# A change to a kernel

A Trainium2 kernel in raw Bass. Each change is traced through the code before it is run; then its result is given, and at the end why.

## The inputs

From the reference program:

~~~python
kernel_name = 'mk_rec_standalone_d1_rec_r8_69cc1f'
_drawn_inputs = setup_inputs
def setup_inputs(seed: int=0):
    np.random.seed(seed)
    _w = jnp.asarray
    def _rec_inputs():
        import jax
        import jax.numpy as jnp
        _rk = jax.random.key(seed)
        r_bottom_output = -0.000185639 + 0.999941 * jax.random.normal(jax.random.fold_in(_rk, 1), (2048, 27, 128), jnp.float32)
        r_bottom_mlp_output = -1.39393e-06 + 0.999914 * jax.random.normal(jax.random.fold_in(_rk, 2), (2048, 128), jnp.float32)
        return (r_bottom_output, r_bottom_mlp_output)
    r_bottom_output, r_bottom_mlp_output = _rec_inputs()
    def _L0_rec_setup():
        import jax, jax.numpy as jnp
        import numpy as np
        B, F, D = (4096, 27, 128)
        NUM_PAIRS = F * (F - 1) // 2
        NUM_INTER = D + NUM_PAIRS + 1
        MLP_SIZES = [1024, 1024, 512, 256]
        OUT_DIM = 1
        _TRIL_I, _TRIL_J = np.tril_indices(F, -1)
        def _interact(bottom_output, bottom_mlp_output):
            dots = jnp.einsum('bfd,bgd->bfg', bottom_output, bottom_output)
            pairs = dots[:, _TRIL_I, _TRIL_J]
            pad = jnp.zeros((bottom_mlp_output.shape[0], 1), bottom_mlp_output.dtype)
            return jnp.concatenate([bottom_mlp_output, pairs, pad], axis=1)
        key = jax.random.key(seed)
        ks = jax.random.split(key, 16)
        inp = {'bottom_output': jax.random.normal(ks[0], (B, F, D), jnp.float32), 'bottom_mlp_output': jax.random.normal(ks[1], (B, D), jnp.float32)}
        dims = [NUM_INTER] + MLP_SIZES
        k = 2
        for li in range(len(MLP_SIZES)):
            fan_in, fan_out = (dims[li], dims[li + 1])
            w = jax.random.normal(ks[k], (fan_out, fan_in), jnp.float32) / np.sqrt(fan_in)
            if li == 0:
                w = w.at[:, -1].set(0.0)
            inp[f'w{li}'] = w
            inp[f'b{li}'] = jnp.zeros((fan_out,), jnp.float32)
            k += 1
        inp['w_out'] = jax.random.normal(ks[k], (OUT_DIM, MLP_SIZES[-1]), jnp.float32) / np.sqrt(MLP_SIZES[-1])
        inp['b_out'] = jnp.zeros((OUT_DIM,), jnp.float32)
        return inp
    _L0_rec_all = _L0_rec_setup()
    _L0_rec_in = {k: v for k, v in _L0_rec_all.items() if k in ('w0', 'b0', 'w1', 'b1', 'w2', 'b2', 'w3', 'b3', 'w_out', 'b_out')}
    del _L0_rec_all
    return {'r_bottom_output': r_bottom_output, 'r_bottom_mlp_output': r_bottom_mlp_output, 'L0_rec_w0': _L0_rec_in['w0'], 'L0_rec_b0': _L0_rec_in['b0'], 'L0_rec_w1': _L0_rec_in['w1'], 'L0_rec_b1': _L0_rec_in['b1'], 'L0_rec_w2': _L0_rec_in['w2'], 'L0_rec_b2': _L0_rec_in['b2'], 'L0_rec_w3': _L0_rec_in['w3'], 'L0_rec_b3': _L0_rec_in['b3'], 'L0_rec_w_out': _L0_rec_in['w_out'], 'L0_rec_b_out': _L0_rec_in['b_out']}
def setup_inputs(seed=0):
    import zlib
    import numpy as np
    out = dict(_drawn_inputs(seed))
    spreads = {'L0_rec_b0': (0.0, 0.8),
     'L0_rec_b1': (0.0, 0.8),
     'L0_rec_b2': (0.0, 0.761),
     'L0_rec_b3': (0.0, 0.678)}
    factors = {}
    for name, (base, spread) in spreads.items():
        noise = np.random.default_rng([zlib.crc32(name.encode()), seed]).standard_normal(out[name].shape)
        drawn = base * np.exp(spread * noise) if base else spread * noise
        out[name] = jnp.asarray(drawn.astype(out[name].dtype))
    for name, factor in factors.items():
        out[name] = (out[name] * factor).astype(out[name].dtype)
    return out
~~~

## The kernel

This version passes the check below.

~~~python
from contextlib import ExitStack
import concourse.bass as bass
from concourse import mybir
F32 = mybir.dt.float32
F32R = mybir.dt.float32r
ALU = mybir.AluOpType
ACT = mybir.ActivationFunctionType
BATCH, FEATS, DIM = 2048, 27, 128
PAIRS = FEATS * (FEATS - 1) // 2
LAYERS = [(DIM + PAIRS + 1, 1024), (1024, 1024), (1024, 512), (512, 256)]
P = 128
CHUNK = 256
CHUNKS = BATCH // CHUNK
GROUP = 4
RUN = CHUNK // GROUP
GROUP_ROWS = GROUP * FEATS
QUAD = 32
UNIT_GROUPS = 4
UNIT_COLS = UNIT_GROUPS * GROUP_ROWS
UNITS = RUN // UNIT_GROUPS
ROWS_RING = 4
K_TILES = [-(-k // P) for k, _ in LAYERS]
M_TILES = [m // P for _, m in LAYERS]
TILE0 = [sum(K_TILES[j] * M_TILES[j] for j in range(n)) for n in range(5)]
K_LAST = LAYERS[0][0] - 3 * P
W0_GROUPS = TILE0[1] // 4
W_GROUPS = TILE0[4] // 4 + 1
W1_HEAD, W0_ALL, SMALL = list(range(9, 17)), list(range(W0_GROUPS)), [W0_GROUPS]
W1_TAIL, W2_ALL, W3_ALL = list(range(17, 25)), list(range(25, 33)), list(range(33, 35))
ORDER = W1_HEAD + W0_ALL + SMALL + W3_ALL + W2_ALL + W1_TAIL
BETWEEN_UNITS, FIRST_BETWEEN = 8, 7
BEFORE_CHUNK = W_GROUPS - len(W1_TAIL)
W0_TURNED = ORDER.index(W0_ALL[-1]) + 1
assert W0_TURNED >= BETWEEN_UNITS
FIRST_SLOT = [sum(M_TILES[:n]) for n in range(4)]
SLOTS = sum(M_TILES)
LAST_LAYER = [(0, 0, 3), (1, 0, 2), (0, 3, 4), (1, 2, 4)]
ACC_RING, TURN_RING, GRAM_RING = 2, 2, 2
GRAM_BANKS = 2
XT_RING, XT_LAG = 4, 2
assert ACC_RING + TURN_RING + GRAM_RING * GRAM_BANKS == 8 and SLOTS % ACC_RING == 0
HOOK = 9
SKIPPED_HOOKS = 0
LOADS = [4]
def slot_of(layer, m):
    return FIRST_SLOT[layer] + m
BAND = [14 if f < 13 else 13 for f in range(FEATS - 1)]
BAND0 = [sum(BAND[:f]) for f in range(FEATS)]
assert BAND0[-1] == PAIRS
def band_pieces():
    out, q = [], 0
    while q < PAIRS:
        f = max(f for f in range(FEATS - 1) if BAND0[f] <= q)
        room = P - q % P
        k, whole = q - BAND0[f] + 1, 1
        n = min(BAND[f] + 1 - k, room)
        if k == 1 and n == BAND[f]:
            while f + whole < FEATS - 1 and BAND[f + whole] == n and (whole + 1) * n <= room:
                whole += 1
        out.append((f, whole, k, n, q))
        q += whole * n
    return out
PIECES = band_pieces()
def band_of_rows():
    out = []
    for a in range(1, FEATS):
        place = []
        for b in range(a):
            flat = min(x for x in (b * FEATS + a, a * FEATS + b) if 1 <= x % (FEATS + 1) <= BAND[x // (FEATS + 1)])
            place.append(BAND0[flat // (FEATS + 1)] + flat % (FEATS + 1) - 1)
        b = 0
        while b < a:
            n = 1
            while b + n < a and place[b + n] - place[b + n - 1] == (place[b + 1] - place[b]) > 0:
                n += 1
            out.append((a * (a - 1) // 2 + b, n, place[b], place[b + 1] - place[b] if n > 1 else 1))
            b += n
    return out
ROW_RUNS = band_of_rows()
assert sorted(q + i * d for _, n, q, d in ROW_RUNS for i in range(n)) == list(range(PAIRS))
def first_steps():
    steps = []
    for u in range(UNITS + XT_LAG):
        if u < UNITS:
            steps.append(("turn", u))
        if u >= XT_LAG:
            steps.append(("gram", u - XT_LAG))
        if 0 <= u - FIRST_BETWEEN < BETWEEN_UNITS:
            steps.append(("weights", u - FIRST_BETWEEN))
    steps += [("weights", n) for n in range(BETWEEN_UNITS, W0_TURNED)] + [("mlp",)]
    return steps + [("weights", n) for n in range(W0_TURNED, BEFORE_CHUNK)] + [("pairs",)]
def chunk_steps(gram, weights=False):
    steps, done, unit = [], 0, 0
    group = BEFORE_CHUNK - SKIPPED_HOOKS if weights else W_GROUPS
    def hook():
        nonlocal unit, group
        if group < W_GROUPS:
            if group >= BEFORE_CHUNK:
                steps.append(("weights", group))
            group += 1
        elif gram and unit < UNITS + XT_LAG:
            if unit < UNITS:
                steps.append(("turn", unit))
            if unit >= XT_LAG:
                steps.append(("gram", unit - XT_LAG))
            unit += 1
    for layer in range(3):
        for m in range(M_TILES[layer]):
            if (layer, m) == (2, 2) and gram:
                steps.append(("mlp",))
            k = 0
            while k < K_TILES[layer]:
                n = K_TILES[layer] - k
                if layer < 2:
                    n = min(n, (HOOK - done % HOOK) // 3)
                steps.append(("mm", layer, m, k, k + n))
                k += n
                done += 3 * n
                if layer < 2 and done % HOOK == 0:
                    hook()
            if layer == 0 and m == 0:
                steps.append(("out",))
    if gram:
        steps.append(("pairs",))
    steps += [("mm", 3, m, k0, k1) for m, k0, k1 in LAST_LAYER]
    return steps
def dlrm_program(nc, x, x_mlp, w0, b0, w1, b1, w2, b2, w3, b3, w_out, b_out, y):
    weights = [w0, w1, w2, w3]
    biases = [b0, b1, b2, b3]
    with ExitStack() as ctx:
        def sb(name, shape, dt=F32):
            return ctx.enter_context(nc.sbuf_tensor(name, shape, dt))
        def sem(name):
            return ctx.enter_context(nc.semaphore(name))
        def shared(*specs):
            with ExitStack() as inner:
                return [inner.enter_context(nc.sbuf_tensor(n, s, F32)) for n, s in specs]
        w_hi = sb("w_hi", [P, TILE0[4] * P], F32R)
        w_lo = sb("w_lo", [P, TILE0[4] * P], F32R)
        w0_ordered, = shared(("w0_ordered", [P, 8, PAIRS + 1]))
        x0 = sb("x0", [P, 4, 2, CHUNK], F32R)
        pairs = sb("pairs", [P, 3, CHUNK])
        h_full = sb("h_full", [P, 2, CHUNK])
        stage_pairs, _, stage_dense = shared(("stage_pairs", [P, 8, PAIRS + 1]), ("stage_gap", [P, 3 * 1024 - 8 * (PAIRS + 1)]),
                                             ("stage_dense", [P, 8, DIM]))
        stage_a, = shared(("stage_a", [P, 4, 1024]))
        h_a = sb("h_a", [P, 8, 2, CHUNK], F32R)
        stage_b, = shared(("stage_b", [P, 4, 1024]))
        h_b = sb("h_b", [P, 8, 2, CHUNK], F32R)
        stage_w3 = sb("stage_w3", [P, 2, 512])
        stage_small = sb("stage_small", [24, P])
        rows = sb("rows", [P, ROWS_RING, UNIT_GROUPS, DIM])
        mlp_rows = sb("mlp_rows", [P, 2, P])
        xt = sb("xt", [P, XT_RING, UNIT_GROUPS, 2, GROUP * QUAD], F32R)
        parts = sb("parts", [P, 2, 2, UNIT_GROUPS, QUAD])
        low_t = sb("low_t", [P, UNIT_GROUPS, QUAD])
        grams = sb("grams", [P, FEATS, RUN])
        ident = sb("ident", [P, P])
        y_row = sb("y_row", [1, CHUNK])
        small_t = sb("small_t", [P, 24])
        wout_hi = sb("wout_hi", [P, 2], F32R)
        wout_lo = sb("wout_lo", [P, 2], F32R)
        bout = sb("bout", [1, 1])
        acc = ctx.enter_context(nc.psum_tensor("acc", [P, ACC_RING, 512], F32))
        turned_ps = ctx.enter_context(nc.psum_tensor("turned_ps", [P, TURN_RING, 512], F32))
        gram_ps = ctx.enter_context(nc.psum_tensor("gram_ps", [P, GRAM_RING * GRAM_BANKS, 512], F32))
        small_loaded = sem("small_loaded")
        w0_loaded = sem("w0_loaded")
        w0_in_order = sem("w0_in_order")
        w0_dense_loaded = sem("w0_dense_loaded")
        w1_head_loaded = [sem(f"w1_head_loaded{i}") for i in range(2)]
        w1_tail_loaded = sem("w1_tail_loaded")
        w2_loaded = [sem(f"w2_loaded{i}") for i in range(2)]
        w3_loaded = sem("w3_loaded")
        rows_loaded = [sem(f"rows_loaded{i}") for i in range(ROWS_RING)]
        mlp_loaded = sem("mlp_loaded")
        ident_ready = sem("ident_ready")
        pairs_zeroed = sem("pairs_zeroed")
        xt_zeroed = sem("xt_zeroed")
        parts_zeroed = sem("parts_zeroed")
        w_turned = sem("w_turned")
        w_hi_done = sem("w_hi_done")
        w_done = sem("w_done")
        turned = sem("turned")
        xt_hi_done = sem("xt_hi_done")
        xt_done = sem("xt_done")
        gram_done = sem("gram_done")
        parts_done = sem("parts_done")
        low_turned = sem("low_turned")
        sum_done = sem("sum_done")
        grams_done = sem("grams_done")
        spilled = sem("spilled")
        gathered = sem("gathered")
        pairs_hi_done = sem("pairs_hi_done")
        pairs_done = sem("pairs_done")
        filled = sem("filled")
        drained = sem("drained")
        high_done = sem("high_done")
        split_done = sem("split_done")
        mlp_turned = sem("mlp_turned")
        mlp_hi_done = sem("mlp_hi_done")
        mlp_done = sem("mlp_done")
        out_filled = sem("out_filled")
        out_drained = sem("out_drained")
        y_stored = sem("y_stored")
        x_view = x.rearrange("(c u j s) f d -> c u (s f) j d", u=UNITS, j=UNIT_GROUPS, s=GROUP)
        mlp_view = x_mlp.rearrange("(c t p) d -> c p t d", t=2, p=P)
        y_view = y.rearrange("(c n) o -> c o n", n=CHUNK)
        blocks = nc.dram_tensor("blocks", (FEATS, FEATS, CHUNK), F32).ap()
        flat_blocks = blocks.rearrange("f g n -> (f g) n")
        def slot_count(c, slot):
            return c * SLOTS + slot + 1
        def acc_slot(slot):
            return acc[:, slot % ACC_RING, 0:CHUNK]
        mlp_bank = turned_ps[:, 0, 0:CHUNK]
        out_bank = turned_ps[0:1, 1, 0:CHUNK]
        def out_tile(layer, m):
            if layer == 1:
                return h_b, m
            return h_a, m + (4 if layer == 3 else 0)
        def in_tile(layer, k, part):
            kk = K_LAST if layer == 0 and k == 3 else P
            src = x0 if layer == 0 else h_b if layer == 2 else h_a
            return src[0:kk, k, part, :]
        def weight(part, layer, m, k):
            kk = K_LAST if layer == 0 and k == 3 else P
            t = TILE0[layer] + m * K_TILES[layer] + k
            return part[0:kk, t * P:(t + 1) * P]
        def weight_bank(n):
            if n < BETWEEN_UNITS:
                return acc[:, n % ACC_RING, :]
            return gram_ps[:, n % (GRAM_RING * GRAM_BANKS), :]
        def tile_of_group(g):
            return 4 * (g if g < W0_GROUPS else g - 1)
        def cols(ap):
            return ap.rearrange("p (s i) -> p s i", s=GROUP)
        def by_sample(ap):
            return ap.rearrange("p (i s) -> p s i", s=GROUP)
        block = ctx.enter_context(nc.Block())
        @block.sync
        def _(sp):
            def load_rows(d, u):
                if not (isinstance(d, int) and d == 0 and u < ROWS_RING):
                    sp.wait_ge(turned, d * UNITS + u + 1 - ROWS_RING)
                r = u % ROWS_RING
                sp.dma_start(rows[0:GROUP_ROWS, r], x_view[d, u]).then_inc(rows_loaded[r], 16)
            def load_weights(dst, w, m0, m1, loaded, k0=0, k1=None):
                sp.dma_start(dst, w.rearrange("(m p) k -> p m k", p=P)[:, m0:m1, k0:k1]).then_inc(loaded, 16)
            def spill(d):
                sp.wait_ge(grams_done, d * UNITS + UNITS)
                for s in range(GROUP):
                    sp.dma_start(blocks[:, :, s * RUN:(s + 1) * RUN],
                                 grams[QUAD * s:QUAD * s + FEATS, :, :]).then_inc(spilled, 16)
            def gather(d):
                sp.wait_ge(spilled, (d + 1) * GROUP * 16)
                if isinstance(d, int) and d == 0:
                    sp.wait_ge(pairs_zeroed, 1)
                for f, nf, k, nk, q in PIECES:
                    src = bass.AP(flat_blocks.tensor, ((FEATS + 1) * f + k) * CHUNK,
                                  [[(FEATS + 1) * CHUNK, nf], [CHUNK, nk], [1, CHUNK]])
                    sp.dma_start(pairs[q % P:q % P + nf * nk, q // P], src).then_inc(gathered, 16)
            def load_mlp(d):
                sp.dma_start(mlp_rows[:, :, :], mlp_view[d]).then_inc(mlp_loaded, 16)
            def store_y(c):
                sp.wait_ge(out_drained, c + 1)
                sp.dma_start(y_view[c], y_row[:, :]).then_inc(y_stored, 16)
            def chunk(c):
                sp.wait_ge(mlp_turned, c + 1)
                load_mlp(c + 1)
                for u in range(ROWS_RING, UNITS):
                    load_rows(c + 1, u)
                    if u == 7 and not (isinstance(c, int) and c == 0):
                        store_y(c - 1)
                spill(c + 1)
                gather(c + 1)
                if not (isinstance(c, int) and c == CHUNKS - 2):
                    for u in range(ROWS_RING):
                        load_rows(c + 2, u)
            for u in range(LOADS[0]):
                load_rows(0, u)
            load_weights(stage_pairs[:, :, :], w0, 0, 8, w0_loaded, k0=DIM)
            for u in range(LOADS[0], 8):
                load_rows(0, u)
            load_weights(stage_b[:, 0:2, :], w1, 0, 2, w1_head_loaded[0])
            for u in range(8, 10):
                load_rows(0, u)
            load_weights(stage_b[:, 2:4, :], w1, 2, 4, w1_head_loaded[1])
            load_rows(0, 10)
            load_mlp(0)
            load_rows(0, 11)
            load_weights(stage_dense[:, :, :], w0, 0, 8, w0_dense_loaded, k1=DIM)
            load_rows(0, 12)
            r = 0
            for b, m in zip(biases + [w_out], M_TILES + [2]):
                src = b.rearrange("o (m p) -> (o m) p", p=P) if b is w_out else b.rearrange("(m p) -> m p", p=P)
                sp.dma_start(stage_small[r:r + m, :], src).then_inc(small_loaded, 16)
                r += m
            sp.dma_start(bout[:, :], b_out.rearrange("(o n) -> o n", o=1)).then_inc(small_loaded, 16)
            load_rows(0, 13)
            load_weights(stage_w3[:, :, :], w3, 0, 2, w3_loaded)
            for u in range(14, UNITS):
                load_rows(0, u)
            sp.wait_ge(w0_in_order, 1)
            load_weights(stage_a[:, 0:3, :], w2, 0, 3, w2_loaded[0])
            sp.wait_ge(w_turned, ORDER.index(W1_HEAD[-1]) + 1)
            load_weights(stage_b[:, :, :], w1, 4, 8, w1_tail_loaded)
            spill(0)
            sp.wait_ge(w_turned, W0_TURNED)
            load_weights(stage_a[:, 3:4, :], w2, 3, 4, w2_loaded[1])
            gather(0)
            for u in range(ROWS_RING):
                load_rows(1, u)
            chunk(0)
            with sp.Fori(1, CHUNKS - 2) as c:
                chunk(c)
            chunk(CHUNKS - 2)
            store_y(CHUNKS - 2)
            store_y(CHUNKS - 1)
            sp.wait_ge(y_stored, 16 * CHUNKS)
        @block.gpsimd
        def _(pool):
            nc.gpsimd.memset(ident[:], 0.0).then_inc(ident_ready, 1)
            pool.wait_ge(ident_ready, 1)
            nc.gpsimd.affine_select(out=ident[:], in_=ident[:], compare_op=ALU.not_equal, fill=1.0, base=0,
                                    pattern=[[-1, P]], channel_multiplier=1).then_inc(ident_ready, 1)
            pool.wait_ge(w0_loaded, 16)
            for col, n, q, step in ROW_RUNS:
                nc.gpsimd.tensor_copy(w0_ordered[:, :, q:q + (n - 1) * step + 1:step], stage_pairs[:, :, col:col + n])
            nc.gpsimd.tensor_copy(w0_ordered[:, :, PAIRS:], stage_pairs[:, :, PAIRS:]).then_inc(w0_in_order, 1)
            pool.wait_ge(w_turned, W0_TURNED)
            nc.gpsimd.memset(pairs[:], 0.0).then_inc(pairs_zeroed, 1)
        @block.tensor
        def _(pe):
            def turn_weights(n):
                g, bank = ORDER[n], weight_bank(n)
                ring = ACC_RING if n < BETWEEN_UNITS else GRAM_RING * GRAM_BANKS
                if n - ring >= (0 if n < BETWEEN_UNITS else BETWEEN_UNITS):
                    pe.wait_ge(w_done, n + 1 - ring)
                elif n >= BETWEEN_UNITS:
                    pe.wait_ge(parts_done, UNITS)
                if g < W0_GROUPS:
                    if g == 0:
                        pe.wait_ge(w0_in_order, 1)
                        pe.wait_ge(w0_dense_loaded, 16)
                    for k in range(4):
                        kk = K_LAST if k == 3 else P
                        src = w0_ordered[:, g, (k - 1) * P:(k - 1) * P + kk] if k else stage_dense[:, g, :]
                        last = nc.tensor.transpose(bank[0:kk, k * P:(k + 1) * P], src, ident[:])
                elif g == W0_GROUPS:
                    pe.wait_ge(small_loaded, 6 * 16)
                    last = nc.tensor.transpose(bank[:, 0:24], stage_small[0:24, :], ident[0:24, 0:24])
                else:
                    m, part = (g - W0_GROUPS - 1) // 2, (g - W0_GROUPS - 1) % 2
                    src, loaded = [(stage_b[:, m % 4], w1_head_loaded[m % 4 // 2]), (stage_b[:, m % 4], w1_tail_loaded),
                                   (stage_a[:, m % 4], w2_loaded[m % 4 // 3]),
                                   (stage_w3.rearrange("p m k -> p (m k)"), w3_loaded)][m // 4]
                    if part == 0:
                        pe.wait_ge(loaded, 16)
                    for k in range(4):
                        at = (4 * part + k) * P
                        last = nc.tensor.transpose(bank[:, k * P:(k + 1) * P], src[:, at:at + P], ident[:])
                last.then_inc(w_turned, 1)
            def turn(d, u):
                r = u % ROWS_RING
                pe.wait_ge(rows_loaded[r], (d * (UNITS // ROWS_RING) + u // ROWS_RING + 1) * 16)
                if not (isinstance(d, int) and d == 0 and u < TURN_RING):
                    pe.wait_ge(xt_done, d * UNITS + u + 1 - TURN_RING)
                if u < 2 and not (isinstance(d, int) and d <= u):
                    pe.wait_ge(mlp_done if u == 0 else out_drained, d - u)
                for j in range(UNIT_GROUPS):
                    last = nc.tensor.transpose(turned_ps[:, u % TURN_RING, j * GROUP_ROWS:(j + 1) * GROUP_ROWS],
                                               rows[0:GROUP_ROWS, r, j, :],
                                               ident[0:GROUP_ROWS, 0:GROUP_ROWS])
                last.then_inc(turned, 1)
            def gram(d, u):
                pe.wait_ge(xt_done, d * UNITS + u + 1)
                if isinstance(d, int) and d == 1 and u == 0:
                    pe.wait_ge(w_done, W_GROUPS)
                if not (isinstance(d, int) and d == 0 and u < GRAM_RING):
                    pe.wait_ge(parts_done, d * UNITS + u + 1 - GRAM_RING)
                for j in range(UNIT_GROUPS):
                    at = j % 2 * 2 * P
                    last = nc.tensor.matmul(gram_ps[:, u % GRAM_RING * GRAM_BANKS + j // 2, at:at + 2 * P], xt[:, u % XT_RING, j, 0, :],
                                            xt[:, u % XT_RING, j].rearrange("p h n -> p (h n)"), start=True, stop=True)
                last.then_inc(gram_done, 1)
            def turn_mlp(d):
                pe.wait_ge(mlp_loaded, (d + 1) * 16)
                pe.wait_ge(xt_done, (d + 1) * UNITS)
                for t in range(2):
                    last = nc.tensor.transpose(mlp_bank[:, t * P:(t + 1) * P], mlp_rows[:, t, :], ident[:])
                last.then_inc(mlp_turned, 1)
            def products(c, layer, m, k0, k1):
                slot = slot_of(layer, m)
                if k0 == 0:
                    if isinstance(c, int) and c == 0 and (layer, m) in ((0, 0), (1, 0), (1, 4)):
                        pe.wait_ge(w_done, {(0, 0): W0_TURNED, (1, 0): BEFORE_CHUNK, (1, 4): W_GROUPS}[layer, m])
                    if not (isinstance(c, int) and c == 0 and slot < ACC_RING):
                        pe.wait_ge(drained, slot_count(c, slot) - ACC_RING)
                for k in range(k0, k1):
                    if layer == 0 and m == 0:
                        if k == 0:
                            pe.wait_ge(mlp_done, c + 1)
                        else:
                            pe.wait_ge(pairs_done, c * 3 + k)
                    if layer > 0 and m == 0:
                        pe.wait_ge(split_done, slot_count(c, slot_of(layer - 1, k)))
                    for n, (wp, xp) in enumerate(((w_hi, 0), (w_hi, 1), (w_lo, 0))):
                        last = nc.tensor.matmul(acc_slot(slot), weight(wp, layer, m, k), in_tile(layer, k, xp),
                                                start=(k == 0 and n == 0), stop=(k == K_TILES[layer] - 1 and n == 2))
                if k1 == K_TILES[layer]:
                    last.then_inc(filled, 1)
            def out_row(c):
                if not (isinstance(c, int) and c == CHUNKS - 1):
                    pe.wait_ge(xt_done, (c + 2) * UNITS)
                for k in range(2):
                    pe.wait_ge(split_done, slot_count(c, slot_of(3, k)))
                    for n, (wp, xp) in enumerate(((wout_hi, 0), (wout_hi, 1), (wout_lo, 0))):
                        last = nc.tensor.matmul(out_bank, wp[:, k:k + 1], h_a[:, 4 + k, xp, :],
                                                start=(k == 0 and n == 0), stop=(k == 1 and n == 2))
                last.then_inc(out_filled, 1)
            def chunk(c):
                ends = isinstance(c, int) and c == CHUNKS - 1
                for step in chunk_steps(not ends, isinstance(c, int) and c == 0):
                    if step[0] == "mm":
                        products(c, *step[1:])
                    elif step[0] == "turn":
                        turn(c + 1, step[1])
                    elif step[0] == "gram":
                        gram(c + 1, step[1])
                    elif step[0] == "weights":
                        turn_weights(step[1])
                    elif step[0] == "out" and not (isinstance(c, int) and c == 0):
                        out_row(c - 1)
                    elif step[0] == "mlp":
                        turn_mlp(c + 1)
            pe.wait_ge(ident_ready, 2)
            for step in first_steps():
                if step[0] == "turn":
                    turn(0, step[1])
                elif step[0] == "gram":
                    gram(0, step[1])
                elif step[0] == "weights":
                    turn_weights(step[1])
                elif step[0] == "mlp":
                    turn_mlp(0)
            chunk(0)
            with pe.Fori(1, CHUNKS - 1) as c:
                chunk(c)
            chunk(CHUNKS - 1)
            out_row(CHUNKS - 1)
        @block.scalar
        def _(act):
            def weights_hi(n):
                g, bank = ORDER[n], weight_bank(n)
                act.wait_ge(w_turned, n + 1)
                t = tile_of_group(g)
                if g == W0_GROUPS:
                    nc.scalar.activation(small_t[:], bank[:, 0:24], ACT.Copy)
                    last = nc.scalar.activation(wout_hi[:], bank[:, 22:24], ACT.Copy)
                elif g < W0_GROUPS:
                    nc.scalar.activation(w_hi[:, t * P:(t + 3) * P], bank[:, 0:3 * P], ACT.Copy)
                    last = nc.scalar.activation(w_hi[0:K_LAST, (t + 3) * P:(t + 4) * P],
                                                bank[0:K_LAST, 3 * P:4 * P], ACT.Copy)
                else:
                    last = nc.scalar.activation(w_hi[:, t * P:(t + 4) * P], bank, ACT.Copy)
                last.then_inc(w_hi_done, 1)
            def turned_hi(d, u):
                act.wait_ge(turned, d * UNITS + u + 1)
                if isinstance(d, int) and d == 0 and u < XT_RING:
                    act.wait_ge(xt_zeroed, 1)
                else:
                    act.wait_ge(gram_done, d * UNITS + u + 1 - XT_RING)
                nc.scalar.activation(
                    xt[:, u % XT_RING, :, 0, :].rearrange("p j (s f) -> p j s f", s=GROUP)[:, :, :, 0:FEATS],
                    turned_ps[:, u % TURN_RING, 0:UNIT_COLS].rearrange("p (j s f) -> p j s f", s=GROUP, f=FEATS),
                    ACT.Copy).then_inc(xt_hi_done, 1)
            def gram_parts(d, u):
                act.wait_ge(gram_done, d * UNITS + u + 1)
                if not (isinstance(d, int) and d == 0 and u < 2):
                    act.wait_ge(grams_done, d * UNITS + u - 1)
                else:
                    act.wait_ge(parts_zeroed, 1)
                b = u % GRAM_RING * GRAM_BANKS
                for s in range(GROUP):
                    quad = slice(QUAD * s, QUAD * s + FEATS)
                    last = nc.scalar.activation(
                        parts[quad, u % 2, :, :, 0:FEATS],
                        gram_ps[quad, b:b + GRAM_BANKS, :].rearrange("p a (b h n) -> p h (a b) n", h=2, n=P)[
                            :, :, :, QUAD * s:QUAD * s + FEATS], ACT.Copy)
                last.then_inc(parts_done, 1)
            def drain(c, layer, m):
                slot = slot_of(layer, m)
                act.wait_ge(filled, slot_count(c, slot))
                if not (isinstance(c, int) and c == 0 and slot < 2):
                    act.wait_ge(split_done, slot_count(c, slot) - 2)
                nc.scalar.activation(h_full[:, slot % 2, :], acc_slot(slot), ACT.Relu,
                                     bias=small_t[:, slot:slot + 1]).then_inc(drained, 1)
            def mlp_hi(d):
                act.wait_ge(mlp_turned, d + 1)
                nc.scalar.activation(cols(x0[:, 0, 0, :]), by_sample(mlp_bank), ACT.Copy).then_inc(mlp_hi_done, 1)
            def pairs_hi(d):
                act.wait_ge(gathered, (d + 1) * 16 * len(PIECES))
                for t in range(3):
                    nc.scalar.activation(x0[:, 1 + t, 0, :], pairs[:, t, :], ACT.Copy).then_inc(pairs_hi_done, 1)
            def out_row(c):
                act.wait_ge(out_filled, c + 1)
                if not (isinstance(c, int) and c == 0):
                    act.wait_ge(y_stored, c * 16)
                nc.scalar.activation(by_sample(y_row[:, :]), cols(out_bank), ACT.Identity,
                                     bias=bout[:, :]).then_inc(out_drained, 1)
            def chunk(c):
                ends = isinstance(c, int) and c == CHUNKS - 1
                for step in chunk_steps(not ends, isinstance(c, int) and c == 0):
                    if step[0] == "mm":
                        _, layer, m, _, k1 = step
                        if k1 == K_TILES[layer]:
                            drain(c, layer, m)
                    elif step[0] == "turn":
                        turned_hi(c + 1, step[1])
                    elif step[0] == "gram":
                        gram_parts(c + 1, step[1])
                    elif step[0] == "weights":
                        weights_hi(step[1])
                    elif step[0] == "mlp":
                        mlp_hi(c + 1)
                    elif step[0] == "pairs":
                        pairs_hi(c + 1)
                    elif step[0] == "out" and not (isinstance(c, int) and c == 0):
                        out_row(c - 1)
            for step in first_steps():
                if step[0] == "turn":
                    turned_hi(0, step[1])
                elif step[0] == "gram":
                    gram_parts(0, step[1])
                elif step[0] == "weights":
                    weights_hi(step[1])
                elif step[0] == "mlp":
                    mlp_hi(0)
                elif step[0] == "pairs":
                    pairs_hi(0)
            chunk(0)
            with act.Fori(1, CHUNKS - 1) as c:
                chunk(c)
            chunk(CHUNKS - 1)
            out_row(CHUNKS - 1)
        @block.vector
        def _(dve):
            def weights_lo(n):
                g, bank = ORDER[n], weight_bank(n)
                dve.wait_ge(w_hi_done, n + 1)
                t = tile_of_group(g)
                if g == W0_GROUPS:
                    last = nc.vector.tensor_tensor(wout_lo[:], bank[:, 22:24], wout_hi[:].bitcast(F32), ALU.subtract)
                elif g < W0_GROUPS:
                    a, b = t * P, (t + 3) * P
                    nc.vector.tensor_tensor(w_lo[:, a:b], bank[:, 0:3 * P], w_hi[:, a:b].bitcast(F32), ALU.subtract)
                    a, b = b, b + P
                    last = nc.vector.tensor_tensor(w_lo[0:K_LAST, a:b], bank[0:K_LAST, 3 * P:4 * P],
                                                   w_hi[0:K_LAST, a:b].bitcast(F32), ALU.subtract)
                else:
                    a, b = t * P, (t + 4) * P
                    last = nc.vector.tensor_tensor(w_lo[:, a:b], bank, w_hi[:, a:b].bitcast(F32), ALU.subtract)
                last.then_inc(w_done, 1)
            def turned_lo(d, u):
                dve.wait_ge(xt_hi_done, d * UNITS + u + 1)
                hi, lo = (xt[:, u % XT_RING, :, h, :].rearrange("p j (s f) -> p j s f", s=GROUP)[:, :, :, 0:FEATS]
                          for h in range(2))
                nc.vector.tensor_tensor(
                    lo, turned_ps[:, u % TURN_RING, 0:UNIT_COLS].rearrange("p (j s f) -> p j s f", s=GROUP, f=FEATS),
                    hi.bitcast(F32), ALU.subtract).then_inc(xt_done, 1)
            def gram_sum(d, u):
                n = d * UNITS + u + 1
                hh, hl = parts[:, u % 2, 0], parts[:, u % 2, 1]
                dve.wait_ge(parts_done, n)
                if not (isinstance(d, int) and d == 0 and u == 0):
                    dve.wait_ge(grams_done, n - 1)
                nc.vector.transpose(low_t[:, :, :].rearrange("p j g -> p (j g)"),
                                    hl.rearrange("p j g -> p (j g)")).then_inc(low_turned, 1)
                nc.vector.tensor_tensor(hh, hh, hl, ALU.add).then_inc(sum_done, 1)
                dve.wait_ge(low_turned, n)
                dve.wait_ge(sum_done, n)
                if not (isinstance(d, int) and d == 0) and u == 0:
                    dve.wait_ge(spilled, d * GROUP * 16)
                nc.vector.tensor_tensor(
                    grams[:, :, u * UNIT_GROUPS:(u + 1) * UNIT_GROUPS].rearrange("p g j -> p j g"),
                    hh[:, :, 0:FEATS], low_t[:, :, 0:FEATS], ALU.add).then_inc(grams_done, 1)
            def split(c, layer, m):
                slot, (h, t) = slot_of(layer, m), out_tile(layer, m)
                full, high, low = h_full[:, slot % 2, :], h[:, t, 0, :], h[:, t, 1, :]
                dve.wait_ge(drained, slot_count(c, slot))
                nc.vector.tensor_copy(high, full).then_inc(high_done, 1)
                dve.wait_ge(high_done, slot_count(c, slot))
                nc.vector.tensor_tensor(low, full, high.bitcast(F32), ALU.subtract).then_inc(split_done, 1)
            def mlp_lo(d):
                dve.wait_ge(mlp_hi_done, d + 1)
                nc.vector.tensor_tensor(cols(x0[:, 0, 1, :]), by_sample(mlp_bank), cols(x0[:, 0, 0, :].bitcast(F32)),
                                        ALU.subtract).then_inc(mlp_done, 1)
            def pairs_lo(d):
                for t in range(3):
                    dve.wait_ge(pairs_hi_done, d * 3 + t + 1)
                    nc.vector.tensor_tensor(x0[:, 1 + t, 1, :], pairs[:, t, :], x0[:, 1 + t, 0, :].bitcast(F32),
                                            ALU.subtract).then_inc(pairs_done, 1)
            def chunk(c):
                ends = isinstance(c, int) and c == CHUNKS - 1
                for step in chunk_steps(not ends, isinstance(c, int) and c == 0):
                    if step[0] == "mm":
                        _, layer, m, _, k1 = step
                        if k1 == K_TILES[layer]:
                            split(c, layer, m)
                    elif step[0] == "turn":
                        turned_lo(c + 1, step[1])
                    elif step[0] == "gram":
                        gram_sum(c + 1, step[1])
                    elif step[0] == "weights":
                        weights_lo(step[1])
                    elif step[0] == "mlp":
                        mlp_lo(c + 1)
                    elif step[0] == "pairs":
                        pairs_lo(c + 1)
            nc.vector.memset(xt[:].bitcast(F32).rearrange("p r j h (s f) -> p (r j h s) f", f=QUAD)[:, :, FEATS:],
                             0.0).then_inc(xt_zeroed, 1)
            nc.vector.memset(parts[:], 0.0).then_inc(parts_zeroed, 1)
            for step in first_steps():
                if step[0] == "turn":
                    turned_lo(0, step[1])
                elif step[0] == "gram":
                    gram_sum(0, step[1])
                elif step[0] == "weights":
                    weights_lo(step[1])
                elif step[0] == "mlp":
                    mlp_lo(0)
                elif step[0] == "pairs":
                    pairs_lo(0)
            chunk(0)
            with dve.Fori(1, CHUNKS - 1) as c:
                chunk(c)
            chunk(CHUNKS - 1)
_INS = ['r_bottom_output', 'r_bottom_mlp_output', 'L0_rec_w0', 'L0_rec_b0', 'L0_rec_w1', 'L0_rec_b1', 'L0_rec_w2',
        'L0_rec_b2', 'L0_rec_w3', 'L0_rec_b3', 'L0_rec_w_out', 'L0_rec_b_out']
_OUTS = [((2048, 1), 'float32')]
def kernel(**inputs):
    import numpy as _np
    import concourse.bacc as _bacc
    from concourse import mybir as _mybir
    from concourse.bass_utils import run_bass_kernel_spmd as _run
    nc = _bacc.Bacc("TRN2", target_bir_lowering=False, num_devices=1, dynamic_dma_scratch_size=2048)
    arrays, args = {}, []
    for name in _INS:
        a = _np.ascontiguousarray(inputs[name])
        arrays[f"in_{name}_dram"] = a
        args.append(nc.dram_tensor(f"in_{name}_dram", a.shape, _mybir.dt.from_np(a.dtype), kind="ExternalInput").ap())
    for i, (shape, dtype) in enumerate(_OUTS):
        dt = _mybir.dt.from_np(_np.dtype(dtype))
        args.append(nc.dram_tensor(f"out_{i}_dram", shape, dt, kind="ExternalOutput").ap())
    dlrm_program(nc, *args)
    r = _run(nc, [arrays], core_ids=[0])
    return r.results[0]["out_0_dram"]
~~~

## The check

Each version is built for the chip and then run in the instruction-level simulator with its race detector on. The run must end, and the outputs must be finite and agree with the reference within bounds. A version can fail by a data race, a semaphore race, a deadlock, NaN or inf, wrong values, a read of memory that it has not written, or a refusal by the build. The simulator fills memory that was never written with NaN and refuses most reads of bytes that still belong to an earlier tile.

## Change 1, to the kernel above

~~~diff
--- before.py
+++ after.py
@@ -78,13 +78,21 @@
     return out
 ROW_RUNS = band_of_rows()
 assert sorted(q + i * d for _, n, q, d in ROW_RUNS for i in range(n)) == list(range(PAIRS))
+def unit_steps(n):
+    steps, g = [], n - XT_LAG
+    if n < UNITS:
+        steps.append(("turn", n))
+    if g >= 1:
+        steps.append(("sum", g - 1))
+    if g >= 0:
+        steps.append(("gram", g))
+    if g == UNITS - 1:
+        steps.append(("sum", g))
+    return steps
 def first_steps():
     steps = []
     for u in range(UNITS + XT_LAG):
-        if u < UNITS:
-            steps.append(("turn", u))
-        if u >= XT_LAG:
-            steps.append(("gram", u - XT_LAG))
+        steps += unit_steps(u)
         if 0 <= u - FIRST_BETWEEN < BETWEEN_UNITS:
             steps.append(("weights", u - FIRST_BETWEEN))
     steps += [("weights", n) for n in range(BETWEEN_UNITS, W0_TURNED)] + [("mlp",)]
@@ -99,10 +107,7 @@
                 steps.append(("weights", group))
             group += 1
         elif gram and unit < UNITS + XT_LAG:
-            if unit < UNITS:
-                steps.append(("turn", unit))
-            if unit >= XT_LAG:
-                steps.append(("gram", unit - XT_LAG))
+            steps.extend(unit_steps(unit))
             unit += 1
     for layer in range(3):
         for m in range(M_TILES[layer]):
@@ -153,7 +158,7 @@
         mlp_rows = sb("mlp_rows", [P, 2, P])
         xt = sb("xt", [P, XT_RING, UNIT_GROUPS, 2, GROUP * QUAD], F32R)
         parts = sb("parts", [P, 2, 2, UNIT_GROUPS, QUAD])
-        low_t = sb("low_t", [P, UNIT_GROUPS, QUAD])
+        low_t = sb("low_t", [P, 2, UNIT_GROUPS, QUAD])
         grams = sb("grams", [P, FEATS, RUN])
         ident = sb("ident", [P, P])
         y_row = sb("y_row", [1, CHUNK])
@@ -568,22 +573,24 @@
                 nc.vector.tensor_tensor(
                     lo, turned_ps[:, u % TURN_RING, 0:UNIT_COLS].rearrange("p (j s f) -> p j s f", s=GROUP, f=FEATS),
                     hi.bitcast(F32), ALU.subtract).then_inc(xt_done, 1)
-            def gram_sum(d, u):
+            def gram_low(d, u):
                 n = d * UNITS + u + 1
                 hh, hl = parts[:, u % 2, 0], parts[:, u % 2, 1]
                 dve.wait_ge(parts_done, n)
-                if not (isinstance(d, int) and d == 0 and u == 0):
-                    dve.wait_ge(grams_done, n - 1)
-                nc.vector.transpose(low_t[:, :, :].rearrange("p j g -> p (j g)"),
+                if not (isinstance(d, int) and d == 0 and u < 2):
+                    dve.wait_ge(grams_done, n - 2)
+                nc.vector.transpose(low_t[:, u % 2].rearrange("p j g -> p (j g)"),
                                     hl.rearrange("p j g -> p (j g)")).then_inc(low_turned, 1)
                 nc.vector.tensor_tensor(hh, hh, hl, ALU.add).then_inc(sum_done, 1)
+            def gram_sum(d, u):
+                n = d * UNITS + u + 1
                 dve.wait_ge(low_turned, n)
                 dve.wait_ge(sum_done, n)
                 if not (isinstance(d, int) and d == 0) and u == 0:
                     dve.wait_ge(spilled, d * GROUP * 16)
                 nc.vector.tensor_tensor(
                     grams[:, :, u * UNIT_GROUPS:(u + 1) * UNIT_GROUPS].rearrange("p g j -> p j g"),
-                    hh[:, :, 0:FEATS], low_t[:, :, 0:FEATS], ALU.add).then_inc(grams_done, 1)
+                    parts[:, u % 2, 0, :, 0:FEATS], low_t[:, u % 2, :, 0:FEATS], ALU.add).then_inc(grams_done, 1)
             def split(c, layer, m):
                 slot, (h, t) = slot_of(layer, m), out_tile(layer, m)
                 full, high, low = h_full[:, slot % 2, :], h[:, t, 0, :], h[:, t, 1, :]
@@ -610,6 +617,8 @@
                     elif step[0] == "turn":
                         turned_lo(c + 1, step[1])
                     elif step[0] == "gram":
+                        gram_low(c + 1, step[1])
+                    elif step[0] == "sum":
                         gram_sum(c + 1, step[1])
                     elif step[0] == "weights":
                         weights_lo(step[1])
@@ -624,6 +633,8 @@
                 if step[0] == "turn":
                     turned_lo(0, step[1])
                 elif step[0] == "gram":
+                    gram_low(0, step[1])
+                elif step[0] == "sum":
                     gram_sum(0, step[1])
                 elif step[0] == "weights":
                     weights_lo(step[1])
~~~

### Trace

1. The hunks, in order.
 - New `unit_steps(n)` emits `turn n`, `sum g-1`, `gram g` with g = n - XT_LAG, and `sum 15` at the end.
 - `first_steps` and `hook` call it in place of the two inline appends.
 - `low_t` grows from [P, 4, 32] to [P, 2, 4, 32].
 - `gram_sum` is cut in two. `gram_low` holds the transpose and the in-place add (`low_turned`, `sum_done`), and its `grams_done` wait moves from n-1 to n-2. `gram_sum` holds the final add into `grams`, reading `parts` and `low_t` at `u % 2`.
 - The vector engine's two dispatch chains gain a `"sum"` case, and `"gram"` now calls `gram_low`.

2. The step list. UNITS = 64/4 = 16 and XT_LAG = 2, so n runs 0..17.
 - n=0, 1: g is negative, only `turn`.
 - n=2: g=0, turn 2, gram 0, no sum.
 - n=3: turn 3, sum 0, gram 1.
 - n=10: turn 10, sum 7, gram 8.
 - n=16: no turn, sum 13, gram 14.
 - n=17: sum 14, gram 15, sum 15.
 Every sum 0..15 occurs once, in order, each after its own gram. Hook count: layers 0 and 1 make 96 + 192 = 288 products, giving 32 hooks. Chunk 0 needs 8 weight groups plus 18 units, 26 in all, so all units are placed.

3. Do the other engines mishandle a `"sum"` step? The PE and ACT chains compare `step[0]` with "mm", "turn", "gram", "weights", "mlp", "pairs" and "out", with no `else`. "sum" matches none and is skipped. Their instruction sequences are unchanged.

4. Is the transposed buffer overwritten while still read? `gram_low(u)` writes `low_t[:, u % 2]`, last read by `gram_sum(u-2)`. It executes `dve.wait_ge(grams_done, n - 2)`.
 - d=0, u=2: n=3, waits for 1, which sum 0 posts.
 - d=0, u=15: n=16, waits for 14, which sum 13 posts.
 - d=1, u=0: n=17, waits for 15, which is sum 14 of chunk 0, slot 0. Since 16 is even, parity carries over.
 - d=1, u=1: waits for 16, which is sum 15, slot 1.
 For d=0, u=0 and 1 there is no earlier reader. The neighbour `gram_sum(u-1)`, issued just before with no wait between, reads the other slot of `low_t` and of `parts`. No overlap.

5. Does the final add see completed inputs? The Trainium skill on VectorE warns that consecutive instructions do not make a read-after-write safe without a semaphore. `gram_sum` keeps `dve.wait_ge(low_turned, n)` and `dve.wait_ge(sum_done, n)`. When sum u is reached, `gram_low(u)` is the latest one issued, so both counters top out at exactly n and no later increment can meet the wait. At n=17, sum 15 directly follows `gram_low(15)` and still carries both waits.

6. Can ACT refill `parts` too early? `gram_parts(u)` waits `grams_done` for d*16 + u - 1, which is sum u-2. That sum waited for its transpose and its in-place add, so all DVE reads and writes of that slot are finished. In turn, `gram_low(u)` waits `parts_done` at n before touching the slot. Holding `parts[u % 2]` for longer stays inside that handshake.

7. Can a different increment meet a `grams_done` wait? At ACT's wait for u-1, sum u-1 may also have been issued. Both increments come from VectorE, whose queue the skill gives as strict FIFO, and each sum is attached to its own engine instruction. The later one cannot post first. `spill(d)` waits for the full d*16 + 16, which only sum 15 supplies.

8. Is there a cycle? Take a middle unit, u=8. ACT `gram_parts(8)` at n=10 needs sum 6. DVE reaches sum 6 at n=9, after `turned_lo(9)`, which needs ACT's `turned_hi(9)` at n=9, before `gram_parts(7)`. PE `gram(8)` needs `parts_done` of unit 6, from n=8. Every wait points to an earlier position. For sum (d, 0), `spilled` at d*64 comes from `spill(d-1)`, which waits only for the sixteen sums of the earlier chunk. On the first pass, sum 15 precedes the weight groups from n=8 on, so `spill(0)` gets its count of 16. At the end of a chunk, `pairs` steps need `gathered`, after all sums. The order is acyclic.

9. `grams` reuse: the wait `spilled, d * GROUP * 16` moved with the write it guards, before sum 0 of each chunk. For d=1 that is 64, the four stores of chunk 0. The wait is not left behind in `gram_low`, which does not write `grams`.

10. Operands. The transpose moves [P, 128] float32 within SBUF in 32x32 blocks, and both sides are contiguous. The final add has shapes [P, 4, 27] on both inputs and output; both SBUF inputs start at partition 0, so the two-quadrant hang does not arise. Gap rows and columns of `parts` were zeroed by the memset, ordered through `parts_zeroed` and `parts_done`. Both `low_t` slots are fully written by a transpose before their first read.

11. Space, in bytes per partition: w_hi and w_lo 139264; x0 + pairs 11264 (w0_ordered overlays them at the same size); h_full 2048; h_a 16384; h_b 16384 (their stages overlay them, each 16384); stage_w3 4096; stage_small 512; rows 8192; mlp_rows 1024; xt 16384; parts 2048; low_t 1024; grams 6912; ident 512; y_row 1024; small_t 96; the two wout 16; bout 4. The total is 227188. The skill gives 229376 active; less `dynamic_dma_scratch_size=2048` leaves 227328. The margin is 140 bytes unpadded, 64 if each small tensor takes 32 bytes. It fits on the printed sizes. Any hidden builder allocation is not printed, so this margin is the weakest point.

12. Weighing. No ordering fault survives. The riskiest new access is the transpose into `low_t[:, u % 2]`, closed by `dve.wait_ge(grams_done, n - 2)` together with the even UNITS. The residual risk is a refusal for space, with the printed sum still below the limit. The forecast is a pass.

Verdict before the run: it passes the check (chance of passing: 80 in 100).

### Result

The version was refused by the build.

~~~text
AssertionError: ran out of SBUF while allocating tensor wout_hi (dt.float32r[128, 2]); need 8B, have 0B (base=229344, top=229344)
  line 666, in kernel: dlrm_program(nc, *args)
  line 166, in dlrm_program: wout_hi = sb("wout_hi", [P, 2], F32R)
  line 137, in sb: return ctx.enter_context(nc.sbuf_tensor(name, shape, dt))
~~~

## Trying a fix

The build refuses `wout_hi`: it needs 8 bytes, and `base` has already met `top` at 229344. The printed tensors before it come to 227168 bytes with the enlarged `low_t`, so 2176 bytes below `base` are not among them: likely the 2048 of scratch and 128 more. Step 11 counted only the 2048 and took the limit as 229376. The changed line is `low_t`, 512 bytes larger. `wout_hi`, `wout_lo` and `bout` still have to fit. A repair must free their room and keep both `low_t` slots. `stage_small` is last read by the transpose of the `SMALL` group, before chunk 0, while `y_row` is first written in chunk 1. Allocating `y_row` over `stage_small` saves exactly 512 bytes and leaves every ring as it is.

~~~diff
--- before.py
+++ after.py
@@ -154,5 +154,6 @@
         h_b = sb("h_b", [P, 8, 2, CHUNK], F32R)
         stage_w3 = sb("stage_w3", [P, 2, 512])
-        stage_small = sb("stage_small", [24, P])
+        stage_small, = shared(("stage_small", [24, P]))
+        y_row = sb("y_row", [1, CHUNK])
         rows = sb("rows", [P, ROWS_RING, UNIT_GROUPS, DIM])
         mlp_rows = sb("mlp_rows", [P, 2, P])
@@ -162,5 +163,4 @@
         grams = sb("grams", [P, FEATS, RUN])
         ident = sb("ident", [P, P])
-        y_row = sb("y_row", [1, CHUNK])
         small_t = sb("small_t", [P, 24])
         wout_hi = sb("wout_hi", [P, 2], F32R)
~~~

`base` before `wout_hi` falls to 228832, leaving 512 bytes for three tensors that take 96 even at 32 bytes each. The new risk is the overlap of `y_row` with `stage_small`. ACT waits for `w_turned` of the `SMALL` group in `weights_hi` before its first `out_row`, so the write follows the transpose's read, which itself waited for all six loads. The split of `gram_sum` has not run yet, but its waits hold on reading; a pass is likely. Chance of passing: 93 in 100.

The patched version passed the check.

The pass confirms that the freed room suffices and that the simulator finds no fault in the overlay or the split `gram_sum`; the patched version was not run on a chip. The patch cures the fault and keeps both `low_t` slots. It gives up no overlap of work, only the separate place of `stage_small`. `stage_w3`, read for the last time before chunk 0 as well, could lie under `y_row` instead. The 128 bytes remain without a printed origin.

## Why change 1 failed

The deciding rule is the one the message applies: a tensor needs free bytes below the builder's `top`, which lies 32 bytes under the active size that the Trainium skill gives for a partition. Before the change, the single-slot `low_t` left 416 bytes spare after the last three tensors, even with each padded to 32 bytes. The build refused the version with change 1, so it gave no program for a chip.

The trace in hindsight. Step 11 went wrong. It formed the right total, 227188, then set it against "leaves 227328" and concluded "It fits on the printed sizes." That limit assumed the builder keeps back nothing except the DMA scratch. The base and top in the message imply 128 further bytes taken besides the tensors and 32 at the top, so 227168 was the usable space and the unpadded total exceeds it by 20 bytes. Those 160 bytes appear in no line printed before the run; a margin of 140 bytes, or 64 with padding, was nevertheless too thin to support 80 per cent. The step did name a hidden builder allocation as its weakest point, but step 12 still ranked the ordering of `low_t` as the riskiest access and forecast a pass.

The deciding steps 2 and 6 hold on a recount: 32 hooks against 26 needed, and the refill of `parts` held back by `grams_done`. One phrase of step 4 is inexact: waits do stand between `gram_sum(u-1)` and the transpose of `gram_low(u)`, on `parts_done` and mostly on `grams_done`, but none of them is for `gram_sum(u-1)`, so the step's argument from separate slots is the one that counts. The patched version keeps the two-slot `low_t`; that it passes agrees with those steps in the simulator.

To carry over. When a change enlarges an SBUF tensor in a kernel already near the limit, add the allocation up in bytes and allow for builder reservations beyond the declared DMA scratch, 160 bytes here. A remaining margin of 64 to 140 bytes is no ground for forecasting that it fits.
